# A change to a kernel

A Trainium2 kernel in raw Bass for eight cores. Each change is traced through the code before it is run; then its result is given, and at the end why.

## The inputs

From the reference program:

~~~python
kernel_name = 'mk_seq_preln_d1_jaxref_1024_e7882f'
def setup_inputs(seed: int = 0):
    np.random.seed(seed)
    _w = jnp.asarray
    def _L0_attn_setup():
        import jax, jax.numpy as jnp
        import numpy as np
        import math
        EMBED_DIM = 1024
        NUM_HEADS = 16
        NUM_KV_HEADS = 16
        DEPTH = 12
        HEAD_DIM = EMBED_DIM // NUM_HEADS // 2
        LAMBDA_INIT = 0.8 - 0.6 * math.exp(-0.3 * DEPTH)
        EPS = 1e-05
        THETA = 0.0001
        def rope(q):
            b, s, h, d = q.shape
            pos = jnp.arange(s, dtype=jnp.float32)[:, None]
            freq = 1.0 / THETA ** (2.0 * jnp.arange(d // 2, dtype=jnp.float32) / d)
            ang = pos * freq
            cos = jnp.cos(ang)[None, :, None, :].astype(q.dtype)
            sin = jnp.sin(ang)[None, :, None, :].astype(q.dtype)
            qr = q.reshape(b, s, h, d // 2, 2)
            q0, q1 = (qr[..., 0], qr[..., 1])
            out = jnp.stack([q0 * cos - q1 * sin, q0 * sin + q1 * cos], axis=-1)
            return out.reshape(q.shape)
        key = jax.random.key(seed)
        ks = jax.random.split(key, 10)
        d = EMBED_DIM
        sd = 1.0 / math.sqrt(d)
        return {'x': jax.random.normal(ks[0], (1, 2048, d), dtype=jnp.float32), 'Wq': jax.random.normal(ks[1], (d, d), dtype=jnp.float32) * sd, 'Wk': jax.random.normal(ks[2], (d, d), dtype=jnp.float32) * sd, 'Wv': jax.random.normal(ks[3], (d, d), dtype=jnp.float32) * sd, 'Wo': jax.random.normal(ks[4], (d, d), dtype=jnp.float32) * sd, 'lambda_q1': jax.random.normal(ks[5], (HEAD_DIM,), dtype=jnp.float32) * 0.1, 'lambda_k1': jax.random.normal(ks[6], (HEAD_DIM,), dtype=jnp.float32) * 0.1, 'lambda_q2': jax.random.normal(ks[7], (HEAD_DIM,), dtype=jnp.float32) * 0.1, 'lambda_k2': jax.random.normal(ks[8], (HEAD_DIM,), dtype=jnp.float32) * 0.1, 'subln_g': jnp.ones((2 * HEAD_DIM,), dtype=jnp.float32)}
    _L0_attn_in = _L0_attn_setup()
    def _L0_ffn_setup():
        import jax, jax.numpy as jnp
        import numpy as np
        B, S, D, E = (4, 4096, 1024, 8)
        key = jax.random.key(seed)
        ks = jax.random.split(key, 6)
        scale = 1.0 / np.sqrt(D)
        return {'tokens': jax.random.normal(ks[0], (B, S, D), dtype=jnp.float32), 'gate_w': jax.random.normal(ks[1], (D, E), dtype=jnp.float32) * scale, 'w0': jax.random.normal(ks[2], (D, D), dtype=jnp.float32) * scale, 'b0': jax.random.normal(ks[3], (D,), dtype=jnp.float32) * 0.01, 'w1': jax.random.normal(ks[4], (D, D), dtype=jnp.float32) * scale, 'b1': jax.random.normal(ks[5], (D,), dtype=jnp.float32) * 0.01}
    _L0_ffn_in = _L0_ffn_setup()
    _d = {
        "L0_attn_x": _L0_attn_in["x"],
        "L0_attn_Wq": _L0_attn_in["Wq"],
        "L0_attn_Wk": _L0_attn_in["Wk"],
        "L0_attn_Wv": _L0_attn_in["Wv"],
        "L0_attn_Wo": _L0_attn_in["Wo"],
        "L0_attn_lambda_q1": _L0_attn_in["lambda_q1"],
        "L0_attn_lambda_k1": _L0_attn_in["lambda_k1"],
        "L0_attn_lambda_q2": _L0_attn_in["lambda_q2"],
        "L0_attn_lambda_k2": _L0_attn_in["lambda_k2"],
        "L0_attn_subln_g": _L0_attn_in["subln_g"],
        "L0_ffn_gate_w": _L0_ffn_in["gate_w"],
        "L0_ffn_w0": _L0_ffn_in["w0"],
        "L0_ffn_b0": _L0_ffn_in["b0"],
        "L0_ffn_w1": _L0_ffn_in["w1"],
        "L0_ffn_b1": _L0_ffn_in["b1"],
    }
    _x0 = _d["L0_attn_x"]
    _d["L0_attn_x"] = jax.random.normal(jax.random.fold_in(jax.random.key(seed), 1), (4, 4096, 1024), dtype=_x0.dtype)
    del _x0
    return _d
~~~

## The kernel

This version passes the check below. Parts that the changes do not touch are left out, as marked.

~~~python
import numpy as np
import ml_dtypes
import concourse.bass as bass
import concourse.mybir as mybir
from concourse.bass_utils import run_bass_kernel_spmd
from contextlib import ExitStack
F32 = mybir.dt.float32
BF16 = mybir.dt.bfloat16
I32 = mybir.dt.int32
AF = mybir.ActivationFunctionType
ALU = mybir.AluOpType
AX = mybir.AxisListType
B, S, D = 4, 4096, 1024
QT = 2048
NT = 32
NCH = 8
LAMBDA_INIT = 0.8 - 0.6 * float(np.exp(-3.6))
EPS = 1e-5
SCALE = float(1.0 / np.sqrt(32.0))
NU = 32
US = 2 * NT
NTL = NU * US
RING = 12
GROUP = 4
XB = 8
BURSTS = (2, 4, 7)
CUTS = (0, 3, 6, NCH)
NORM_STEP = 25
ROOT_STEP = 20
ROOT_BITS = float(0x5F3759DF)
class Count:
    def __init__(self):
        self.n = 0
    def up(self, by=1):
        self.n += by
        return self.n
def unit_order():
    order = [(p, qc) for p in range(4) for qc in range(3)]
    order += [(p, qc) for qc in range(2) for p in (4, 5)]
    order += [(p, qc) for qc in range(2) for p in (6, 7)]
    order += [(p, 2) for p in range(4, 8)]
    order += [(p, 3) for p in range(8)]
    return order
ORDER = unit_order()
FRESH = [u == 0 or ORDER[u][0] != ORDER[u - 1][0] for u in range(32)]
TAIL_AT = (19 * 8, 19 * 8 + 34, 19 * 8 + 68)
CHUNK_AT = {19: 0, 23: 1, 27: 2}
def unit(u):
    return ORDER[u]
def load_number(u):
    return sum(FRESH[:u + 1]) - 1
def last_unit(n):
    return max(u for u in range(NU) if load_number(u) == n)
def key_seq(u, m):
    return 2 * load_number(u) + m
def key_end(ks):
    return (2 * last_unit(ks // 2) + ks % 2 + 1) * NT
def value_seq(u):
    return load_number(u)
def value_end(vs):
    return (2 * last_unit(vs) + 2) * NT
def chunk_stored(qc, b, u):
    return 16 * sum(1 for v in range(u + 1) if ORDER[v][1] == qc and v % 2 == b)
def norm_of(u):
    if u < 15 and u % 5 in (1, 2, 3):
        return (u // 5 + 1, u % 5 - 1)
    return None
def side_of(u, k):
    g = 8 * u + k
# ... lines 70 to 79 left out
    return ()
def burst_of(u, ls):
    slot, r = ls // 8, ls % 8
    places = (3, 4, 7) if slot == 3 and norm_of(u) else BURSTS
    return (slot, places.index(r)) if u < NU and r in places else (None, None)
def tail_slot(u, k):
    for c in range(3):
        if 0 <= 8 * u + k - TAIL_AT[c] < 34:
            return c, 8 * u + k - TAIL_AT[c]
    return None, None
def tail_of(c, s):
    if s < 8:
# ... lines 92 to 101 left out
    return ()
def part_of(u, ls):
    slot, b = burst_of(u, ls)
    labels = side_of(u, slot) if slot is not None else ()
    if len(labels) == 1:
        return labels[0], CUTS[b], CUTS[b + 1]
    if len(labels) == 2:
        c, s = tail_slot(u, slot)
        n = 3 * (s - 9) + b
        if n < 16:
# ... lines 112 to 114 left out
            return ("g", c, t), 4 * n - 8, 4 * n - 4
    return None, 0, 0
def value_order():
    values, sums, k, g = [], [], 0, 0
    for i in range(NTL + US):
        u, ls = i // US, i % US
        busy = part_of(u, ls)[0]
        due, group = [], None
        if not busy and g < NTL // GROUP and i >= GROUP * g + GROUP + 1:
            group = g
# ... lines 125 to 134 left out
def last_labels():
    order = []
    for t in range(4):
        order += [("e", 3, 0, t, 0), ("e", 3, 0, t, 1)]
        if t < 3:
            order.append(("g", 3, t))
        if t == 2:
            order.append(("g", 3, 3))
    return order + [("e", 3, 1, t, h) for t in range(4) for h in range(2)]
LAST = last_labels()
LAST_OUT = [("wo", 3, t, h) for t in range(4) for h in range(2)]
def use_numbers():
    use, rot = {}, {}
    def add(label):
        use[label] = len(use)
        if label[0] in "kq" and label[-1] == 1:
            rot[label[:3]] = len(rot)
# ... lines 152 to 167 left out
    first = len(use)
    for u in range(NU + 1):
        for ls in range(US):
            if ls == NORM_STEP and norm_of(u):
                add(("n",) + norm_of(u))
            label, lo, hi = part_of(u, ls)
            if label and lo == 0:
                add(label)
# ... lines 176 to 179 left out
USE, ROT, FIRST_MAIN, FIRST_END = use_numbers()
VALUES, SUMS = value_order()
def stored_all(kind, q, b):
    return 32 * sum(1 for k, r in ROT.items() if k[:2] == (kind, q) and r % 2 == b)
def square_set(q, ev):
    if q == 0:
        return ((0, None), (0, ("n", 0, 0)), (1, None))[ev]
    return ((0, ("n", 0, 1) if q == 1 else ("n", q - 1, 2)),
            (1, ("n", 0, 2) if q == 1 else ("n", q - 1, 1)),
            (0, ("n", q, 0)))[ev]
def build_program():
    nc = bass.Bass("TRN2", target_bir_lowering=False)
    def din(name, shape, dt=F32):
        return nc.dram_tensor(name, shape, dt, kind="ExternalInput").ap()
    def dint(name, shape, dt=BF16):
        return nc.dram_tensor(name, shape, dt, kind="Internal").ap()
# ... lines 196 to 204 left out
    b1_d = din("b1", [1, D])
    gvec_d = din("gvec", [128, 1])
    lamv_d = din("lamv", [1, 128])
    cos_d = din("cosT", [128, S], BF16)
# ... lines 209 to 213 left out
    out_d = nc.dram_tensor("out", [QT, D], F32, kind="ExternalOutput").ap()
# ... lines 215 to 220 left out
    def sem(name):
        return st.enter_context(nc.semaphore(name))
    def sb(scope, name, shape, dt):
        return scope.enter_context(nc.sbuf_tensor(name, shape, dt))
    def ps(scope, name, shape, dt):
        return scope.enter_context(nc.psum_tensor(name, shape, dt))
# ... lines 227 to 242 left out
    s_pe = sem("s_pe")
    s_re = sem("s_re")
    s_rt = sem("s_rt")
    s_sqt = sem("s_sqt")
    s_sqv = sem("s_sqv")
    s_kst = [[sem(f"s_kst{q}_{b}") for b in range(2)] for q in range(4)]
    s_qst = [[sem(f"s_qst{q}_{b}") for b in range(2)] for q in range(4)]
    s_vst = [[sem(f"s_vst{q}_{b}") for b in range(2)] for q in range(4)]
    s_mp = sem("s_mp")
    s_ml = sem("s_ml")
    s_ms = sem("s_ms")
    s_mr = sem("s_mr")
    s_mst = sem("s_mst")
    s_kz = sem("s_kz")
    s_kld = [sem(f"s_kld{i}") for i in range(3)]
    s_qld = [sem(f"s_qld{i}") for i in range(3)]
    s_vld = [sem(f"s_vld{i}") for i in range(2)]
    s_smm = sem("s_smm")
    s_se = sem("s_se")
    s_satt = sem("s_satt")
    s_zb = sem("s_zb")
    s_xy = sem("s_xy")
    s_zf = sem("s_zf")
    s_can = sem("s_can")
    s_ast = [[sem(f"s_ast{i}_{b}") for b in range(2)] for i in range(4)]
    s_w2 = sem("s_w2")
    s_atl = sem("s_atl")
    s_x1l = [sem(f"s_x1l{i}") for i in range(4)]
    s_r2 = sem("s_r2")
    s_h2 = sem("s_h2")
    s_h2t = sem("s_h2t")
    s_g1 = sem("s_g1")
    s_g2 = sem("s_g2")
    s_ge = sem("s_ge")
    s_sil = sem("s_sil")
    s_y = sem("s_y")
    s_tt = sem("s_tt")
    s_te = sem("s_te")
    s_fin = [sem(f"s_fin{i}") for i in range(4)]
    s_out = [sem(f"s_out{i}") for i in range(4)]
    s_dv = sem("s_dv")
    identb = sb(st, "identb_s", [128, 128], BF16)
    identf = sb(st, "identf_s", [128, 128], F32)
    ones32 = sb(st, "ones32_s", [128, 32], BF16)
    blk8 = sb(st, "blk8_s", [128, 32], BF16)
    ones8 = sb(st, "ones8", [8, 512], BF16)
    gvec = sb(st, "gvec_s", [128, 1], F32)
    gg = sb(st, "gg_s", [128, 1], F32)
    lamv = sb(st, "lamv_s", [128, 128], F32)
    lamp = sb(st, "lamp", [128, 64], F32)
    lamr = sb(st, "lamr", [128, 8], F32)
    lamneg = sb(st, "lamneg", [128, 1], F32)
    mx = sb(st, "mx", [32, 16], F32)
    red = sb(st, "red", [128, 1], F32)
    mv = sb(st, "mv", [128, 16], F32)
    bst = sb(st, "bst", [128, 24], F32)
    rst = sb(st, "rst", [128, 16], F32)
    rsp = sb(st, "rsp", [128, 32], F32)
    Kb = [sb(st, f"Kb{i}", [128, S], BF16) for i in range(3)]
    xvs = ExitStack()
# ... lines 303 to 311 left out
    zq = sb(st, "zq", [128, 16], F32)
    zm = sb(st, "zm", [128, 16], F32)
    zl = sb(st, "zl", [128, 16], F32)
    zi = sb(st, "zi", [128, 16], F32)
    zrep = zt
    hbs = ExitStack()
# ... lines 318 to 380 left out
    PRO_BANKS = (psP, psX, psY, psZ, pr[0], pr[1])
    OUT_BANKS = (psX, psY, psZ, psP, pn[0], pn[1], pn[2], pn[3])
    END_BANKS = (psZ, psP, pn[0], pn[1], pn[2], pn[3])
    def bank_of(label):
        k = USE[label]
        if k < FIRST_MAIN:
            return PRO_BANKS[k % 6]
        if k < FIRST_END:
            return psP
        if label in LAST_OUT:
            return OUT_BANKS[LAST_OUT.index(label)]
        return END_BANKS[LAST.index(label) % 6]
    def taken_before(label):
        k = USE[label]
        if k < FIRST_MAIN:
            return max(k - 5, 0)
        if k < FIRST_END:
            return k
        n = LAST.index(label)
        return USE[LAST_OUT[2 + n] if n < 6 else LAST[n - 6]] + 1
    def tanh_of(c, e, t):
        return h2[t % 2] if c < 3 or t < 2 else h2f[t % 2]
    hT_v = hT.rearrange("p (c t) -> p c t", c=NCH)
    attn_v = attn_s.rearrange("(g p) t -> p g t", p=128)
    def sync_program(sp):
        def load_tile(t):
            if t >= XB:
                sp.wait_ge(s_h, t - XB + 1)
            sp.dma_start(out=xb[t % XB][:, :], in_=x_d[t * 128:(t + 1) * 128, :]
                         ).then_inc(s_xld[t % XB], 16)
# ... lines 411 to 414 left out
        for dst, src in ((identf, identf_d), (ones32, ones32_d),
                         (blk8, blk8_d), (gvec, gvec_d)):
            sp.dma_start(out=dst[:, :], in_=src[:, :]).then_inc(s_cst, 16)
        sp.dma_start(out=lamv[:, :], in_=lamv_d[0:1, :].partition_broadcast(128)).then_inc(s_cst, 16)
# ... lines 419 to 442 left out
        def load_values(u):
            vs, p = value_seq(u), unit(u)[0]
            for i in range(2):
                sp.wait_ge(s_vst[p // 2][i], 128)
            if vs >= 2:
                sp.wait_ge(s_satt, value_end(vs - 2))
            sp.dma_start(out=Vb[vs % 2][:, :], in_=V_s[p, :, :]).then_inc(s_vld[vs % 2], 16)
# ... lines 450 to 465 left out
        def load_shifts(u):
            p = unit(u)[0]
            q, b = p // 2, u % 3
            sp.wait_ge(s_mst, 16 * (q + 1))
            for m in range(2):
                for hd in range(2):
                    m8 = 4 * (p % 2) + 2 * hd + m
                    sp.dma_start(out=Qb[b][m][64 * hd + 32:64 * hd + 33, :],
                                 in_=M_s[q, m8:m8 + 1, :]).then_inc(s_qld[b], 16)
        def load_chunk(c):
            n = NCH if c < 3 else NCH - 1
            for b in range(2):
                sp.wait_ge(s_ast[c][b], chunk_stored(c, b, NU - 1 if c < 3 else NU - 2))
            if c == 0:
                sp.wait_ge(s_w2, 16)
# ... lines 481 to 484 left out
            for t in range(4):
# ... lines 486 to 488 left out
                sp.dma_start(out=x1[t][:, :], in_=x_d[r:r + 128, :]).then_inc(s_x1l[t], 16)
        for u in range(NU):
            new = FRESH[u]
            if new:
# ... lines 493 to 510 left out
    def tensor_program(te):
        te.wait_ge(s_idb, 16)
        def open_use(label):
            if taken_before(label) > 0:
                te.wait_ge(s_pe, taken_before(label))
            return bank_of(label)
# ... lines 517 to 538 left out
        def norms(q, ev):
            bank = open_use(("n", q, ev))
            sq = (sqA, sqB)[square_set(q, ev)[0]]
            c0 = 4 if ev == 1 else 0
            te.wait_ge(s_sqv, ROT[("q", q, 3) if ev == 2 else ("k", q, c0 + 3)] + 1)
            for j in range(4):
                mm = te.matmul(bank[32 * j:32 * j + 32, :], blk8[:, :], sq[j][:, :],
                               start=True, stop=True, tile_position=(0, 32 * j),
                               skip_group_check=True)
            mm.then_inc(s_pu, 1)
# ... lines 549 to 624 left out
        def out_proj(label, lo, hi):
            _, c, t, h = label
            bank = open_use(label) if lo == 0 else bank_of(label)
            if lo == 0:
                te.wait_ge(s_w2, 16 * 6)
                te.wait_ge(s_atl, 16 * (c + 1))
            for cc in range(lo, hi):
                mm = te.matmul(bank[:, :], attT[:, cc * 512 + t * 128:cc * 512 + t * 128 + 128],
                               wo[:, cc * D + h * 512:cc * D + h * 512 + 512],
                               start=(cc == 0), stop=(cc == NCH - 1), skip_group_check=True)
            if hi == NCH:
                mm.then_inc(s_pu, 1)
        def turn_h2(label, lo, hi):
            _, c, t, a = label
            bank = open_use(label) if lo == 0 else bank_of(label)
            if lo == 0:
                te.wait_ge(s_h2, 4 * c + t + 1)
            for j in range(lo // 2, hi // 2):
                f = (4 * a + j) * 128
                mm = te.transpose(bank[:, j * 128:j * 128 + 128], h2[t % 2][:, f:f + 128], identf[:, :])
            if hi == NCH:
                mm.then_inc(s_pu, 1)
# ... lines 647 to 659 left out
        def expert(label, lo, hi):
            _, c, e, t, h = label
            bank = open_use(label) if lo == 0 else bank_of(label)
            if lo == 0:
                te.wait_ge(s_h2t, 8 * c + 2 * t + 2)
            for cc in range(lo, hi):
                mm = te.matmul(bank[:, :], h2T[t][:, cc * 128:cc * 128 + 128],
                               wT[e][:, cc * D + h * 512:cc * D + h * 512 + 512],
                               start=(cc == 0), stop=(cc == NCH - 1), skip_group_check=True)
            if hi == NCH:
                mm.then_inc(s_pu, 1)
        def side(label, lo, hi):
            kind = label[0]
            if kind in "kqv":
                project(label, lo, hi)
            elif kind == "wo":
                out_proj(label, lo, hi)
            elif kind == "t":
                turn_h2(label, lo, hi)
            elif kind == "g":
                gate(label, lo, hi)
            else:
                expert(label, lo, hi)
        for i in range(NTL + US):
            u, ls = i // US, i % US
            if i < NTL:
                score_tile(i)
            if SUMS[i] is not None:
                sum_tiles(SUMS[i])
            for k in VALUES[i]:
                value_tile(k)
            if u < NU and ls == NORM_STEP and norm_of(u):
                norms(norm_of(u)[0], norm_of(u)[1])
            label, lo, hi = part_of(u, ls)
            if label:
                side(label, lo, hi)
        def last_proj(t, h, lo, hi):
            bank = bank_of(("wo", 3, t, h))
            for cc in range(lo, hi):
                mm = te.matmul(bank[:, :], attT[:, cc * 512 + t * 128:cc * 512 + t * 128 + 128],
                               wo[:, cc * D + h * 512:cc * D + h * 512 + 512],
                               start=(cc == 0), stop=(cc == NCH - 1), skip_group_check=True)
            return mm
        def turn_last(t):
            te.wait_ge(s_h2, 12 + t + 1)
            for a, bank in ((0, psX), (1, psY)):
                if t == 0:
                    te.wait_ge(s_pe, USE[("wo", 3, 0, a)] + 1)
                else:
                    te.wait_ge(s_te, 2 * (t - 1) + a + 1)
                for j in range(4):
                    f = (4 * a + j) * 128
                    mm = te.transpose(bank[:, j * 128:j * 128 + 128], h2[t % 2][:, f:f + 128],
                                      identf[:, :])
                mm.then_inc(s_tt, 1)
# ... lines 715 to 719 left out
        last_proj(1, 1, 0, NCH - 1)
        te.wait_ge(s_zf, 2 * NU)
        last_proj(1, 0, 0, NCH - 1)
        te.wait_ge(s_xy, 2 * NU)
        last_proj(0, 0, 0, NCH - 1)
        last_proj(0, 1, 0, NCH - 1)
        te.wait_ge(s_can, NU)
        for t in range(4):
            for h in range(2):
# ... lines 729 to 735 left out
    def vector_program(ve):
        dv = Count()
        def step(inst):
            inst.then_inc(s_dv, 1)
            ve.wait_ge(s_dv, dv.up())
        def inverse_root(y, x, a):
            step(ve.tensor_scalar(y.bitcast(I32), x.bitcast(I32), -0.5, ROOT_BITS, op0=ALU.mult,
                                  op1=ALU.add))
            for _ in range(3):
                step(ve.scalar_tensor_tensor(a, y, -0.5, y, op0=ALU.mult, op1=ALU.mult))
                step(ve.tensor_tensor(a, a, x, op=ALU.mult))
                step(ve.scalar_tensor_tensor(y, a, 1.5, y, op0=ALU.add, op1=ALU.mult))
        ve.memset(ones8[:, :], 1.0)
        def lambda_products():
            ve.wait_ge(s_cst, 80)
            ve.tensor_scalar(gg[:, :], gvec[:, :], float(1.0 - LAMBDA_INIT), None, op0=ALU.mult)
            ve.tensor_tensor(lamp[:, 0:32], lamv[:, 0:32], lamv[:, 32:64], op=ALU.mult)
            step(ve.tensor_tensor(lamp[:, 32:64], lamv[:, 64:96], lamv[:, 96:128], op=ALU.mult))
            ve.reduce_sum(lamr[:, 0:1], lamp[:, 0:32], axis=AX.X)
            ve.reduce_sum(lamr[:, 1:2], lamp[:, 32:64], axis=AX.X).then_inc(s_lam, 1)
        def lambda_weight():
            ve.wait_ge(s_lam, 2)
            step(ve.tensor_tensor(lamr[:, 4:5], lamr[:, 2:3], lamr[:, 3:4], op=ALU.subtract))
            step(ve.tensor_scalar(lamneg[:, :], lamr[:, 4:5], float(LAMBDA_INIT), -1.0, op0=ALU.add,
                                  op1=ALU.mult))
        def stats(t):
            a, o = t % XB, 2 * (t % XB)
            b0 = 12 * (t % 2)
            ve.wait_ge(s_xld[a], 16 * (t // XB + 1))
            ve.bn_stats(bst[:, b0:b0 + 6], xb[a][:, 0:512])
            step(ve.bn_stats(bst[:, b0 + 6:b0 + 12], xb[a][:, 512:1024]))
            step(ve.bn_aggr(mv[:, o:o + 2], bst[:, b0:b0 + 12]))
            ve.tensor_scalar(rsp[:, a:a + 1], mv[:, o + 1:o + 2], float(EPS), None, op0=ALU.add
                             ).then_inc(s_var, 1)
        def shift(t):
            a, o = t % XB, 2 * (t % XB)
            ve.wait_ge(s_rstd, t + 1)
            ve.tensor_scalar(rsp[:, 16 + a:17 + a], mv[:, o:o + 1], rsp[:, 8 + a:9 + a], -1.0,
                             op0=ALU.mult, op1=ALU.mult).then_inc(s_nmr, 1)
        def rotate(label):
# ... lines 776 to 790 left out
        def keep_values(label):
            _, q, vt = label
            ve.wait_ge(s_pu, USE[label] + 1)
            if vt >= 2:
                ve.wait_ge(s_vst[q][vt % 2], 16 * (vt // 2))
            elif q >= 1:
                ve.wait_ge(s_vst[q - 1][vt % 2], 128)
            ve.tensor_copy(vst[vt % 2][:, :], bank_of(label)[:, :]).then_inc(s_pe, 1)
        def largest(q, ev):
            label = ("n", q, ev)
            ve.wait_ge(s_pu, USE[label] + 1)
            ve.reduce_max(red[:, :], bank_of(label)[:, :], axis=AX.X).then_inc(s_pe, 1)
            ve.wait_ge(s_pe, USE[label] + 1)
            for j in range(4):
                i = ve.tensor_copy(mx[:, 4 * ev + j:4 * ev + j + 1], red[32 * j:32 * j + 32, :])
            step(i)
        def shift_product():
            ve.reduce_max(mx[:, 12:13], mx[:, 0:8], axis=AX.X)
            step(ve.reduce_max(mx[:, 13:14], mx[:, 8:12], axis=AX.X))
            ve.tensor_tensor(mx[:, 14:15], mx[:, 12:13], mx[:, 13:14], op=ALU.mult).then_inc(s_mp, 1)
        def shift_row(q):
            ve.wait_ge(s_ms, q + 1)
            if q >= 1:
                ve.wait_ge(s_mst, 16 * q)
            ve.tensor_scalar(mrow[:, :], ones8[:, :], mx[0:8, 15:16], -1.0, op0=ALU.mult,
                             op1=ALU.mult).then_inc(s_mr, 1)
        for t in range(3):
# ... lines 818 to 845 left out
        def take_sums(n):
            if n % 2 == 0 and n >= 2:
                ve.wait_ge(s_can, n // 2)
            ve.wait_ge(s_zb, (n + 1) * NT // GROUP)
            ve.transpose(zt[:, :], psZ[:, :]).then_inc(s_zf, 1)
            ve.wait_ge(s_zf, n + 1)
        def take_values(n):
            ve.wait_ge(s_satt, (n + 1) * NT)
            step(ve.tensor_copy(xs[:, :], psX[:, :]))
            ve.tensor_tensor(asum[:, :], xs[:, :], psY[:, :], op=ALU.add).then_inc(s_xy, 1)
        def invert():
            zt3 = zt.rearrange("p (b r) -> p b r", r=32)
            step(ve.tensor_tensor(zr[0:64, :], zt3[0:64, :, 0], zt3[64:128, :, 0], op=ALU.add))
            step(ve.reciprocal(zr[0:64, :], zr[0:64, :]))
            for part in range(4):
                h0 = 32 * (part // 2)
                i = ve.tensor_copy(zq[32 * part:32 * part + 32, :], zr[h0:h0 + 32, :])
            step(i)
        def spread(small):
            step(ve.transpose(zrep.rearrange("p (b r) -> p b r", r=32)[:, :, :],
                              small[:, :].unsqueeze(2).to_broadcast([128, 16, 32])))
        def first_map(u):
            ve.wait_ge(s_xy, 2 * u + 1)
            step(ve.tensor_tensor(t1[u % 2][:, :], asum[:, :], zrep[:, :], op=ALU.mult))
        def second_map(u):
            ve.wait_ge(s_xy, 2 * u + 2)
            step(ve.tensor_tensor(xs[:, :], asum[:, :], zrep[:, :], op=ALU.mult))
            step(ve.scalar_tensor_tensor(t1[u % 2][:, :], xs[:, :], lamneg[:, 0:1], t1[u % 2][:, :],
                                         op0=ALU.mult, op1=ALU.add))
        def turn_squares(u):
            step(ve.tensor_tensor(xs[:, :], t1[u % 2][:, :], t1[u % 2][:, :], op=ALU.mult))
            step(ve.transpose(zt[:, :], xs[:, :]))
        def mean_square():
            step(ve.reduce_sum(zp[:, :], zt.rearrange("p (b r) -> p b r", r=32)[:, :, :], axis=AX.X))
            for g in range(4):
                h0 = 64 * (g // 2)
                step(ve.tensor_tensor(zm[32 * g:32 * g + 32, :], zp[h0:h0 + 32, :],
                                      zp[h0 + 32:h0 + 64, :], op=ALU.add))
            step(ve.tensor_scalar(zm[:, :], zm[:, :], 1.0 / 64, float(EPS), op0=ALU.mult, op1=ALU.add))
        def finish_unit(u):
            spread(zi)
            if u >= 2:
                p, qc = unit(u - 2)
                ve.wait_ge(s_ast[qc][u % 2], chunk_stored(qc, u % 2, u - 2))
            dst = anbuf[u % 2][:, :]
            if u == NU - 1:
                ve.wait_ge(s_pu, USE[("wo", 2, 3, 1)] + 1)
                dst = attT[:, (NCH - 1) * 512:NCH * 512]
            ve.scalar_tensor_tensor(dst, t1[u % 2][:, :], gg[:, 0:1], zrep[:, :],
                                    op0=ALU.mult, op1=ALU.mult).then_inc(s_can, 1)
        def add_residual(label):
            _, c, t, h = label
            ve.wait_ge(s_pu, USE[label] + 1)
            ve.wait_ge(s_x1l[t], 16 * (c + 1))
            ve.tensor_tensor(x1[t][:, h * 512:h * 512 + 512], bank_of(label)[:, :],
                             x1[t][:, h * 512:h * 512 + 512], op=ALU.add).then_inc(s_pe, 1)
        def keep_turned(label):
            _, c, t, a = label
            ve.wait_ge(s_pu, USE[label] + 1)
            if 4 * c + t >= 2:
                ve.wait_ge(s_h2t, 2 * (4 * c + t - 2) + a + 1)
            ve.tensor_copy(h2f[t % 2][:, a * 512:a * 512 + 512], bank_of(label)[:, :]
                           ).then_inc(s_pe, 1)
        def keep_logits(label):
            _, c, t = label
            ve.wait_ge(s_pu, USE[label] + 1)
            ve.tensor_copy(lg[:, 8 * t:8 * t + 8], bank_of(label)[:, 0:8]).then_inc(s_pe, 1)
        def keep_expert(label):
            _, c, e, t, h = label
            ve.wait_ge(s_pu, USE[label] + 1)
            if e == 0 and c >= 1 and h == 0:
                ve.wait_ge(s_out[t], 16 * c)
            if e == 1:
                ve.wait_ge(s_y, 8 * c + t + 1)
            ve.tensor_tensor(zb[t][:, h * 512:h * 512 + 512], bank_of(label)[:, :],
                             bbc[e][:, h * 512:h * 512 + 512], op=ALU.add).then_inc(s_pe, 1)
# ... lines 922 to 935 left out
        def stats2(c, t):
            ve.wait_ge(s_pe, USE[("wo", c, t, 1)] + 1)
            ve.bn_stats(bst[:, 0:6], x1[t][:, 0:512])
            step(ve.bn_stats(bst[:, 6:12], x1[t][:, 512:1024]))
            step(ve.bn_aggr(mv[:, 2 * t:2 * t + 2], bst[:, 0:12]))
            if t == 3:
                step(ve.tensor_scalar(rst[:, 0:4], mv[:, 0:8].rearrange("p (t k) -> p t k", k=2)[:, :, 1],
                                      float(EPS), None, op0=ALU.add))
                inverse_root(rst[:, 4:8], rst[:, 0:4], rst[:, 8:12])
        def normalize2(c, t):
            if 4 * c + t >= 2:
                ct = (c, t - 2) if t >= 2 else (c - 1, t + 2)
                ve.wait_ge(s_pu, USE[("t", ct[0], ct[1], 1)] + 1)
            ve.tensor_scalar(h2[t % 2][:, :], x1[t][:, :], mv[:, 2 * t:2 * t + 1], rst[:, 4 + t:5 + t],
                             op0=ALU.subtract, op1=ALU.mult).then_inc(s_h2, 1)
        def first_choice(c):
# ... lines 952 to 967 left out
        def gate_factors(c):
            ve.wait_ge(s_ge, 2 * c + 2)
            step(ve.reduce_sum(gs[:, 20:24], lgd.rearrange("p (t e) -> p t e", e=8)[:, :, :], axis=AX.X))
            step(ve.reciprocal(gs[:, 24:28], gs[:, 20:24]))
            ve.scalar_tensor_tensor(gs[:, 32:36], gs[:, 4:8], 0.5, gs[:, 24:28], op0=ALU.mult,
                                    op1=ALU.mult)
            step(ve.tensor_tensor(gs[:, 28:32], gs[:, 12:16], gs[:, 40:44], op=ALU.mult))
            step(ve.scalar_tensor_tensor(gs[:, 36:40], gs[:, 28:32], 0.5, gs[:, 24:28], op0=ALU.mult,
                                         op1=ALU.mult))
        def mix(c, e, t):
            ve.wait_ge(s_sil, 8 * c + 4 * e + t + 1)
            step(ve.scalar_tensor_tensor(zb[t][:, :], tanh_of(c, e, t)[:, :], 1.0, zb[t][:, :],
                                         op0=ALU.add, op1=ALU.mult))
        def add_expert(c, e, t):
            dst = (x1[t], zb[t])[e]
            ve.scalar_tensor_tensor(dst[:, :], zb[t][:, :], gs[:, 32 + 4 * e + t:33 + 4 * e + t],
                                    x1[t][:, :], op0=ALU.mult, op1=ALU.add).then_inc(s_y, 1)
# ... lines 985 to 1004 left out
        for i in range(NTL + US):
            u, ls = i // US, i % US
            if ls == 1 and u >= 1:
                take_sums(2 * u - 1)
            if ls == 33 and u < NU:
                take_sums(2 * u)
            if ls == 3 and u >= 1:
                take_values(2 * u - 1)
            if ls == 35 and u < NU:
                take_values(2 * u)
            label, lo, hi = part_of(u, ls)
            if label and hi == NCH:
                take(label)
            slot, b = burst_of(u, ls)
            if b == 2 and tail_slot(u, slot)[0] is not None:
                after(*tail_slot(u, slot))
            if (ls == 8 and u >= 1) or (ls == 40 and u < NU):
                invert()
                spread(zq)
            if ls == 8 and u >= 1:
                second_map(u - 1)
            if ls == 16 and u >= 1:
                turn_squares(u - 1)
                mean_square()
            if ls == ROOT_STEP and u >= 1:
                inverse_root(zi[:, :], zm[:, :], zl[:, :])
            if ls == 40 and u < NU:
                first_map(u)
            if u < NU and ls == NORM_STEP and norm_of(u):
                largest(norm_of(u)[0], norm_of(u)[1])
                if norm_of(u)[1] == 2:
                    shift_product()
            if ls == 28 and u >= 1:
                finish_unit(u - 1)
            if ls == 31 and u < NU and norm_of(u) and norm_of(u)[1] == 2:
                shift_row(norm_of(u)[0])
        def stats_last(t):
            ve.wait_ge(s_pe, USE[("wo", 3, t, 1)] + 1)
            ve.bn_stats(bst[:, 0:6], x1[t][:, 0:512])
            step(ve.bn_stats(bst[:, 6:12], x1[t][:, 512:1024]))
            step(ve.bn_aggr(mv[:, 2 * t:2 * t + 2], bst[:, 0:12]))
            step(ve.tensor_scalar(rst[:, t:t + 1], mv[:, 2 * t + 1:2 * t + 2], float(EPS), None,
                                  op0=ALU.add))
            inverse_root(rst[:, 4 + t:5 + t], rst[:, t:t + 1], rst[:, 8 + t:9 + t])
            ve.tensor_scalar(rst[:, 12 + t:13 + t], mv[:, 2 * t:2 * t + 1], rst[:, 4 + t:5 + t], -1.0,
                             op0=ALU.mult, op1=ALU.mult).then_inc(s_r2, 1)
        def add_half(t, h):
            ve.wait_ge(s_sil, 28 + 2 * t + h + 1)
            f = slice(h * 512, h * 512 + 512)
            step(ve.scalar_tensor_tensor(zb[t][:, f], tanh_of(3, 1, t)[:, f], 1.0, zb[t][:, f],
                                         op0=ALU.add, op1=ALU.mult))
            ve.scalar_tensor_tensor(zb[t][:, f], zb[t][:, f], gs[:, 36 + t:37 + t], x1[t][:, f],
                                    op0=ALU.mult, op1=ALU.add).then_inc(s_y, 1)
        for t in range(4):
            take(("wo", 3, t, 0))
            take(("wo", 3, t, 1))
            stats_last(t)
        for label in LAST:
            take(label)
            if label == ("g", 3, 3):
                first_choice(3)
            if label == ("e", 3, 0, 3, 1):
                gate_factors(3)
                for t in range(2):
                    mix(3, 0, t)
                    add_expert(3, 0, t)
            if label[0] == "e" and label[2] == 1:
                t, h = label[3], label[4]
                if h == 0 and t >= 1:
# ... lines 1074 to 1080 left out
    def scalar_program(sc):
        def lambda_exps():
            sc.wait_ge(s_lam, 1)
            sc.activation(lamr[:, 2:3], lamr[:, 0:1], AF.Exp)
            sc.activation(lamr[:, 3:4], lamr[:, 1:2], AF.Exp).then_inc(s_lam, 1)
        def rstd(t):
            a = t % XB
            sc.wait_ge(s_var, t + 1)
            sc.activation(rsp[:, 24 + a:25 + a], rsp[:, a:a + 1], AF.Ln).then_inc(s_lnl, 1)
            sc.wait_ge(s_lnl, t + 1)
            sc.activation(rsp[:, 8 + a:9 + a], rsp[:, 24 + a:25 + a], AF.Exp, scale=-0.5
                          ).then_inc(s_rstd, 1)
        def normalize(t):
            a, b = t % XB, t % 2
            sc.wait_ge(s_nmr, t + 1)
            if t >= 2:
                sc.wait_ge(s_tr, t - 1)
            sc.activation(hb[b][:, :], xb[a][:, :], AF.Identity, bias=rsp[:, 16 + a:17 + a],
                          scale=rsp[:, 8 + a:9 + a]).then_inc(s_h, 1)
        def keep_turned(t):
            sc.wait_ge(s_tr, t + 1)
            sc.copy(hT_v[:, :, t * 128:(t + 1) * 128],
                    trb[t % 2].rearrange("p (c f) -> p c f", c=NCH)[:, :, :]).then_inc(s_ht, 1)
        rstd(0)
        rstd(1)
        for t in range(NT):
            normalize(t)
            if t >= 1:
                keep_turned(t - 1)
            if t + 2 < NT:
                rstd(t + 2)
            if t == 5:
                lambda_exps()
        keep_turned(NT - 1)
        def shift_root(q):
            sc.wait_ge(s_mp, q + 1)
            sc.activation(mx[:, 14:15], mx[:, 14:15], AF.Ln).then_inc(s_ml, 1)
            sc.wait_ge(s_ml, q + 1)
            sc.activation(mx[:, 15:16], mx[:, 14:15], AF.Exp, scale=0.5).then_inc(s_ms, 1)
        def gate_exp(c):
            sc.wait_ge(s_g1, c + 1)
            sc.activation(lgd[:, :], lgd[:, :], AF.Exp).then_inc(s_ge, 1)
            sc.wait_ge(s_g2, c + 1)
            sc.activation(gs[:, 40:44], gs[:, 16:20], AF.Exp).then_inc(s_ge, 1)
        def tanh_half(c, e, t):
            sc.wait_ge(s_pe, USE[("e", c, e, t, 1)] + 1)
            if c == 3:
                sc.wait_ge(s_h2t, 32)
            elif e == 0 and t < 2:
                sc.wait_ge(s_pu, USE[("t", c, t + 2, 1)] + 1)
            else:
                sc.wait_ge(s_y, 8 * c + 4 * e + t - 1)
            sc.activation(tanh_of(c, e, t)[:, :], zb[t][:, :], AF.Tanh, scale=0.5).then_inc(s_sil, 1)
        def between(c, s):
            if s == 16:
                gate_exp(c)
            if s in (17, 19, 21, 23):
                tanh_half(c, 0, (s - 17) // 2)
            if s in (26, 28, 30, 32):
                tanh_half(c, 1, (s - 26) // 2)
        shift_root(0)
        sc.wait_ge(s_pe, FIRST_MAIN)
        for i in range(NTL + US):
            u, ls = i // US, i % US
            p, r = i % 2, i % RING
            if i < NTL:
                sc.wait_ge(s_smm, i + 1)
                if i >= RING and (i - RING) % GROUP == 0:
                    sc.wait_ge(s_zb, (i - RING) // GROUP + 1)
                    sc.wait_ge(s_satt, i - RING + GROUP)
                sc.activation(pt[:, r * 1024:r * 1024 + 1024], psS[:, p * 1024:p * 1024 + 1024],
                              AF.Exp, scale=SCALE).then_inc(s_se, 1)
            if ls == 29 and u < NU and norm_of(u) and norm_of(u)[1] == 2:
                shift_root(norm_of(u)[0])
            slot, b = burst_of(u, ls)
            if b == 1 and tail_slot(u, slot)[0] is not None:
                between(*tail_slot(u, slot))
        def normalize_last(t):
            sc.wait_ge(s_r2, t + 1)
            if t < 2:
                sc.wait_ge(s_y, 20 + t + 3)
            else:
                sc.wait_ge(s_tt, 2 * (t - 2) + 2)
            sc.activation(h2[t % 2][:, :], x1[t][:, :], AF.Identity, bias=rst[:, 12 + t:13 + t],
                          scale=rst[:, 4 + t:5 + t]).then_inc(s_h2, 1)
        def keep_last(t):
            for a, bank in ((0, psX), (1, psY)):
                sc.wait_ge(s_tt, 2 * t + a + 1)
                sc.wait_ge(s_h2t, 2 * (12 + t - 2) + a + 1)
                sc.copy(h2f[t % 2][:, a * 512:a * 512 + 512], bank[:, :]).then_inc(s_te, 1)
        def tanh_last(t, h):
            f = slice(h * 512, h * 512 + 512)
            sc.wait_ge(s_pe, USE[("e", 3, 1, t, h)] + 1)
            sc.wait_ge(s_y, (25, 26, 27, 30)[t])
            sc.activation(tanh_of(3, 1, t)[:, f], zb[t][:, f], AF.Tanh, scale=0.5).then_inc(s_sil, 1)
        for t in range(4):
            normalize_last(t)
            keep_last(t)
        gate_exp(3)
        for t in range(4):
            tanh_half(3, 0, t)
        for t in range(4):
            for h in range(2):
                tanh_last(t, h)
    def gpsimd_program(gp):
        def load_weight(kind, q):
            dst, src, done = {"k": (wk, wk_d, s_wk), "q": (wq, wq_d, s_wq), "v": (wv, wv_d, s_wv)}[kind]
            if q >= 1:
                last = {"k": ("k", q - 1, 7, 1), "q": ("q", q - 1, 3, 1), "v": ("v", q - 1, 15)}
                gp.wait_ge(s_pu, USE[last[kind]] + 1)
            gp.dma_start(out=dst.rearrange("p (c f) -> p c f", c=NCH)[:, :, :],
                         in_=src.rearrange("(c p) f -> p c f", p=128)[:, :, q * 256:q * 256 + 256]
                         ).then_inc(done, 16)
        for kind in "kqv":
            load_weight(kind, 0)
        for b in range(3):
            gp.memset(Kb[b][:, :], 1.0)
            for m in range(2):
                i = gp.memset(Qb[b][m][:, :], 0.0)
        i.then_inc(s_kz, 1)
        stored = [None, None]
        def rotate(kind, q, c):
            r = ROT[(kind, q, c)]
            b = r % 2
            done = (s_kst if kind == "k" else s_qst)[q][b]
            gp.wait_ge(s_pe, USE[(kind, q, c, 1)] + 1)
            if stored[b] is not None:
                gp.wait_ge(stored[b][0], stored[b][1])
            gp.tensor_tensor(Est[b][:, :], tec[:, :], tos[:, :], op=ALU.subtract).then_inc(s_re, 1)
# ... lines 1210 to 1213 left out
            for e, src in ((0, Est[b]), (1, Ost[b])):
                gp.dma_start(out=dram[q, e, :, c * 512:c * 512 + 512], in_=src[:, :]
                             ).then_inc(done, 16)
            n = stored[b][1] if stored[b] is not None and stored[b][0] is done else 0
            stored[b] = (done, n + 32)
            ev = 2 if kind == "q" else c // 4
# ... lines 1220 to 1227 left out
        def store_values(q, vt):
            b = vt % 2
            gp.wait_ge(s_pe, USE[("v", q, vt)] + 1)
            gp.dma_start(out=V_s.rearrange("r p f -> p r f")[:, 2 * q:2 * q + 2, vt * 256:vt * 256 + 256],
                         in_=vst[b].rearrange("p (r f) -> p r f", r=2)[:, :, :]
                         ).then_inc(s_vst[q][b], 16)
        def store_row(q):
            gp.wait_ge(s_mr, q + 1)
            gp.dma_start(out=M_s[q, :, :], in_=mrow[:, :]).then_inc(s_mst, 16)
# ... lines 1237 to 1245 left out
        def store_unit(u):
            p, qc = unit(u)
            gp.wait_ge(s_can, u + 1)
            gp.dma_start(out=attn_s[p * 128:(p + 1) * 128, qc * 512:qc * 512 + 512],
                         in_=anbuf[u % 2][:, :]).then_inc(s_ast[qc][u % 2], 16)
# ... lines 1251 to 1264 left out
        def cast_turned(c, t, a):
            if c < 3:
                gp.wait_ge(s_pe, USE[("t", c, t, a)] + 1)
            else:
                gp.wait_ge(s_te, 2 * t + a + 1)
            if c >= 1 and a == 0:
                gp.wait_ge(s_pu, USE[("e", c - 1, 1, t, 1)] + 1)
            gp.tensor_copy(h2T[t][:, a * 512:a * 512 + 512], h2f[t % 2][:, a * 512:a * 512 + 512]
                           ).then_inc(s_h2t, 1)
        def store_out(c, t):
            r = c * 512 + t * 128
            gp.wait_ge(s_y, 8 * c + 4 + t + 1)
            gp.dma_start(out=out_d[r:r + 128, :], in_=zb[t][:, :]).then_inc(s_out[t], 16)
        for u in range(NU + 1):
            for slot in range(8):
                for label in side_of(u, slot) if u < NU else ():
                    if label[0] in "kq" and label[3] == 1:
                        rotate(label[0], label[1], label[2])
                    if label[0] == "v":
                        store_values(label[1], label[2])
                    if label[0] == "t":
                        cast_turned(label[1], label[2], label[3])
                if slot == 3 and 1 <= u < NU:
                    store_unit(u - 1)
                if slot == 4 and u < NU and norm_of(u) and norm_of(u)[1] == 2:
                    store_row(norm_of(u)[0])
                c, s = tail_slot(u, slot)
# ... lines 1292 to 1303 left out
        def _(sync):
            sync_program(sync)
        @block.tensor
        def _(tensor):
            tensor_program(tensor)
        @block.vector
        def _(vector):
            vector_program(vector)
        @block.scalar
        def _(scalar):
            scalar_program(scalar)
        @block.gpsimd
        def _(gpsimd):
            gpsimd_program(gpsimd)
    st.close()
    return nc
def _rope_tables():
    d = 32
    e = (2.0 * np.arange(d // 2, dtype=np.float32) / np.float32(d)).astype(np.float32)
    freq = (np.float32(1.0) / (np.float32(0.0001) ** e)).astype(np.float32)
    pos = np.arange(S, dtype=np.float32)[:, None]
    ang = (pos * freq[None, :]).astype(np.float32)
    return np.cos(ang).astype(np.float32), np.sin(ang).astype(np.float32)
def _quads(w):
    v = w.reshape(D, 4, 8, 16, 2).transpose(0, 1, 4, 2, 3)
    return np.ascontiguousarray(v.reshape(D, D))
_NC_CACHE = {}
def kernel(L0_attn_x, L0_attn_Wq, L0_attn_Wk, L0_attn_Wv, L0_attn_Wo,
           L0_attn_lambda_q1, L0_attn_lambda_k1, L0_attn_lambda_q2, L0_attn_lambda_k2,
           L0_attn_subln_g, L0_ffn_gate_w, L0_ffn_w0, L0_ffn_b0, L0_ffn_w1, L0_ffn_b1):
    def f32(a):
        return np.ascontiguousarray(np.asarray(a, dtype=np.float32))
# ... lines 1336 to 1340 left out
    shared = {
# ... lines 1342 to 1345 left out
        "gvec": np.tile(f32(L0_attn_subln_g), 2).reshape(128, 1), "lamv": lamv,
        "identb": ident.astype(ml_dtypes.bfloat16), "identf": ident,
        "ones32": np.ones((128, 32), dtype=np.float32).astype(ml_dtypes.bfloat16),
        "blk8": np.tile(np.kron(np.eye(8, dtype=np.float32), np.ones((16, 1), dtype=np.float32)),
# ... lines 1350 to 1355 left out
    for core in range(8):
# ... lines 1357 to 1361 left out
        m["cosT"] = np.ascontiguousarray(np.tile(cosT[order].T, (8, 1))).astype(ml_dtypes.bfloat16)
        m["sinT"] = np.ascontiguousarray(np.tile(sinT[order].T, (8, 1))).astype(ml_dtypes.bfloat16)
# ... lines 1364 to 1371 left out
~~~

## The check

Each version is built for the chip and then run in the instruction-level simulator with its race detector on. The run must end, and the outputs must be finite and agree with the reference within bounds. A version can fail by a data race, a semaphore race, a deadlock, NaN or inf, wrong values, a read of memory that it has not written, or a refusal by the build. The simulator fills memory that was never written with NaN and refuses most reads of bytes that still belong to an earlier tile.

## Change 1, to the kernel above

~~~diff
--- before.py
+++ after.py
@@ -263,11 +263,16 @@
     s_zb = sem("s_zb")
     s_xy = sem("s_xy")
     s_zf = sem("s_zf")
+    s_cu = sem("s_cu")
+    s_cl = sem("s_cl")
+    s_cr = sem("s_cr")
     s_can = sem("s_can")
     s_ast = [[sem(f"s_ast{i}_{b}") for b in range(2)] for i in range(4)]
     s_w2 = sem("s_w2")
     s_atl = sem("s_atl")
     s_x1l = [sem(f"s_x1l{i}") for i in range(4)]
+    s_v2 = sem("s_v2")
+    s_l2 = sem("s_l2")
     s_r2 = sem("s_r2")
     s_h2 = sem("s_h2")
     s_h2t = sem("s_h2t")
@@ -276,6 +281,7 @@
     s_ge = sem("s_ge")
     s_sil = sem("s_sil")
     s_y = sem("s_y")
+    s_nm = sem("s_nm")
     s_tt = sem("s_tt")
     s_te = sem("s_te")
     s_fin = [sem(f"s_fin{i}") for i in range(4)]
@@ -875,14 +881,20 @@
         def turn_squares(u):
             step(ve.tensor_tensor(xs[:, :], t1[u % 2][:, :], t1[u % 2][:, :], op=ALU.mult))
             step(ve.transpose(zt[:, :], xs[:, :]))
-        def mean_square():
+        def mean_square(u):
             step(ve.reduce_sum(zp[:, :], zt.rearrange("p (b r) -> p b r", r=32)[:, :, :], axis=AX.X))
             for g in range(4):
                 h0 = 64 * (g // 2)
                 step(ve.tensor_tensor(zm[32 * g:32 * g + 32, :], zp[h0:h0 + 32, :],
                                       zp[h0 + 32:h0 + 64, :], op=ALU.add))
-            step(ve.tensor_scalar(zm[:, :], zm[:, :], 1.0 / 64, float(EPS), op0=ALU.mult, op1=ALU.add))
+            i = ve.tensor_scalar(zm[:, :], zm[:, :], 1.0 / 64, float(EPS), op0=ALU.mult, op1=ALU.add)
+            if u < NU - 1:
+                step(i)
+            else:
+                i.then_inc(s_cu, 1)
         def finish_unit(u):
+            if u == NU - 1:
+                ve.wait_ge(s_cr, 1)
             spread(zi)
             if u >= 2:
                 p, qc = unit(u - 2)
@@ -1025,8 +1037,8 @@
                 second_map(u - 1)
             if ls == 16 and u >= 1:
                 turn_squares(u - 1)
-                mean_square()
-            if ls == ROOT_STEP and u >= 1:
+                mean_square(u - 1)
+            if ls == ROOT_STEP and 1 <= u < NU:
                 inverse_root(zi[:, :], zm[:, :], zl[:, :])
             if ls == 40 and u < NU:
                 first_map(u)
@@ -1043,11 +1055,8 @@
             ve.bn_stats(bst[:, 0:6], x1[t][:, 0:512])
             step(ve.bn_stats(bst[:, 6:12], x1[t][:, 512:1024]))
             step(ve.bn_aggr(mv[:, 2 * t:2 * t + 2], bst[:, 0:12]))
-            step(ve.tensor_scalar(rst[:, t:t + 1], mv[:, 2 * t + 1:2 * t + 2], float(EPS), None,
-                                  op0=ALU.add))
-            inverse_root(rst[:, 4 + t:5 + t], rst[:, t:t + 1], rst[:, 8 + t:9 + t])
-            ve.tensor_scalar(rst[:, 12 + t:13 + t], mv[:, 2 * t:2 * t + 1], rst[:, 4 + t:5 + t], -1.0,
-                             op0=ALU.mult, op1=ALU.mult).then_inc(s_r2, 1)
+            ve.tensor_scalar(rst[:, t:t + 1], mv[:, 2 * t + 1:2 * t + 2], float(EPS), None, op0=ALU.add
+                             ).then_inc(s_v2, 1)
         def add_half(t, h):
             ve.wait_ge(s_sil, 28 + 2 * t + h + 1)
             f = slice(h * 512, h * 512 + 512)
@@ -1117,6 +1126,12 @@
             sc.activation(mx[:, 14:15], mx[:, 14:15], AF.Ln).then_inc(s_ml, 1)
             sc.wait_ge(s_ml, q + 1)
             sc.activation(mx[:, 15:16], mx[:, 14:15], AF.Exp, scale=0.5).then_inc(s_ms, 1)
+        def last_root():
+            sc.activation(zl[:, 0:1], gvec[:, :], AF.Ln, scale=0.0, bias=1.0)
+            sc.wait_ge(s_cu, 1)
+            sc.activation(zl[:, :], zm[:, :], AF.Ln).then_inc(s_cl, 1)
+            sc.wait_ge(s_cl, 1)
+            sc.activation(zi[:, :], zl[:, :], AF.Exp, scale=-0.5).then_inc(s_cr, 1)
         def gate_exp(c):
             sc.wait_ge(s_g1, c + 1)
             sc.activation(lgd[:, :], lgd[:, :], AF.Exp).then_inc(s_ge, 1)
@@ -1156,7 +1171,18 @@
             if b == 1 and tail_slot(u, slot)[0] is not None:
                 between(*tail_slot(u, slot))
         def normalize_last(t):
+            sc.wait_ge(s_v2, t + 1)
+            sc.activation(rst[:, 8 + t:9 + t], rst[:, t:t + 1], AF.Ln).then_inc(s_l2, 1)
+            sc.activation(mv[:, 8 + t:9 + t], mv[:, 2 * t:2 * t + 1], AF.Identity, scale=-1.0
+                          ).then_inc(s_nm, 1)
+            sc.wait_ge(s_l2, t + 1)
+            sc.activation(rst[:, 4 + t:5 + t], rst[:, 8 + t:9 + t], AF.Exp, scale=-0.5
+                          ).then_inc(s_r2, 1)
             sc.wait_ge(s_r2, t + 1)
+            sc.wait_ge(s_nm, 2 * t + 1)
+            sc.activation(rst[:, 12 + t:13 + t], mv[:, 8 + t:9 + t], AF.Identity,
+                          scale=rst[:, 4 + t:5 + t]).then_inc(s_nm, 1)
+            sc.wait_ge(s_nm, 2 * t + 2)
             if t < 2:
                 sc.wait_ge(s_y, 20 + t + 3)
             else:
@@ -1176,6 +1202,7 @@
         for t in range(4):
             normalize_last(t)
             keep_last(t)
+        sc.activation(zl[:, 0:1], zi[:, 0:1], AF.Tanh)
         gate_exp(3)
         for t in range(4):
             tanh_half(3, 0, t)
~~~

### Trace

1. The diff, hunk by hunk.
   - Semaphores: `s_cu`, `s_cl`, `s_cr`, `s_v2`, `s_l2` and `s_nm` are added.
   - `mean_square(u)`: it takes the unit number. For u = 31 its last instruction increments `s_cu` instead of passing through `step`.
   - `finish_unit(u)`: for u = 31 it first waits `s_cr >= 1`, then reads `zi` through `spread`.
   - Vector main loop: it calls `mean_square(u - 1)`, and `inverse_root(zi, zm, zl)` now runs only for 1 <= u < 32.
   - `stats_last(t)`: it loses the vector inverse root and the product in `rst` columns 12 to 15. It ends with an increment of `s_v2` on `rst[:, t:t + 1]`.
   - `last_root()`: a new function in `scalar_program` (Ln into `zl`, Exp into `zi`, touching `s_cu`, `s_cl`, `s_cr`).
   - `normalize_last(t)`: it gains Ln, a negation of the mean into `mv` column 8 + t, Exp into `rst` column 4 + t, and a scaled product into `rst` column 12 + t.
   - Scalar tail: a one-column Tanh from `zi` into `zl` before `gate_exp(3)`.

2. Semaphore budget. The printed declarations from `s_pe` to `s_dv` come to well under 150 with their lists expanded (8 each for `s_kst`, `s_qst`, `s_vst` and `s_ast`). The Trainium skill's overview gives 256 per NeuronCore. Some declarations are left out, so the total cannot be formed, but six more is a small growth. No space is added, since every new operand lies in an existing tensor.

3. `mean_square(u)` by hand. The loop runs i from 0 to NTL + US - 1, so u goes from 0 to 32.
   - At u = 1, ls = 16, the call is `mean_square(0)`. Since 0 < 31, the `step` form runs, as before.
   - At u = 16 the argument is 15, and the same holds.
   - At u = 32 the argument is 31, and `i.then_inc(s_cu, 1)` runs. `s_cu` becomes 1, once in the whole program.
   - Could the missing `step` upset the `s_dv` counts? `dv.up()` is called only inside `step`, which also attaches the increment, so both sides skip together. The counts stay aligned.
   - Does a later vector instruction read `zm` without a wait? At u = 32 the old reader was `inverse_root`, now excluded by `1 <= u < NU`. No printed vector line after that reads `zm`, so nothing is unordered there.

4. Who then writes `zi` for unit 31? At u = 1 to 31, ls = 20, `inverse_root(zi[:, :], zm[:, :], zl[:, :])` serves units 0 to 30. At u = 32 the only intended producer is `last_root`, whose line is `sc.activation(zi[:, :], zl[:, :], AF.Exp, scale=-0.5).then_inc(s_cr, 1)`.

5. The wait. At u = 32, ls = 28, the vector loop reaches `finish_unit(31)`, where `if u == NU - 1: ve.wait_ge(s_cr, 1)` holds. `s_cr` starts at 0 and needs one increment. The only line that increments `s_cr` is inside `last_root`, so the question is where `last_root` is called.

6. Search for the call in the scalar program.
   - After the prologue come `shift_root(0)` and `sc.wait_ge(s_pe, FIRST_MAIN)`.
   - The main loop contains the exponentials, `shift_root(norm_of(u)[0])` at ls = 29, and `between(*tail_slot(u, slot))`.
   - `between` calls `gate_exp` and `tanh_half` only.
   - After the loop come the definitions of `normalize_last`, `keep_last` and `tanh_last`, then the loop of `normalize_last(t)` and `keep_last(t)`, the added Tanh, `gate_exp(3)`, the `tanh_half` loop and the `tanh_last` loop.
   - None of these calls `last_root()`.

7. Could the call lie in an unprinted line? `scalar_program` is printed from its `def` to the start of `gpsimd_program` with no gap. `last_root` is a local name there, so no other engine's function can call it. The hunk offsets agree with this: `-1117 +1126` is +9, six lines are added, `-1156 +1171` is +15, eleven more are added, and `-1176 +1202` is +26. No unlisted inserted line fits between them. The function is dead code, and neither its Ln of `gvec` nor its Exp is ever issued.

8. Consequence, run forward. At u = 32, ls = 16, `s_cu` reaches 1 and nobody waits on it. At ls = 28 the vector stream stops at `s_cr >= 1` with `s_cr` = 0. The skill's ScalarE and VectorE queues are in order, and the wait stands in the vector instruction stream, so `stats_last`, the loop over `LAST` and all else after it never issue.
   - `s_can` stays at 31, because the increment to 32 is on the product in `finish_unit(31)`.
   - TensorE stops at `te.wait_ge(s_can, NU)` before the last projections.
   - ScalarE reaches `normalize_last(0)` and stops at `sc.wait_ge(s_v2, 1)`, since `s_v2` comes from `stats_last(0)`.
   - GpSimd's `cast_turned` for c = 3 waits on `s_te`, which comes from `keep_last` behind the same stop.
   - No engine can raise `s_cr`, so the wait never clears.

9. Remaining places, briefly. In `normalize_last`, the Ln, the Exp on `s_l2`, the mean negation and the product on `s_nm` follow in order. For t = 0 `s_nm` goes 1 then 2, and for t = 3 it goes 7 then 8, matching `2 * t + 1` and `2 * t + 2`. `mv` columns 8 to 11 lie within the 16-wide tensor, and printed `stats_last` and `stats2` touch only columns 0 to 7. Operands are SBUF with a per-partition `scale`, which the skill's ScalarE page allows. The counts would meet, but the code is never reached past its first wait.

10. Could another failure be met earlier? Before ls = 28 of u = 32 the executed changes are the `s_cu` increment and the omitted `inverse_root`. Neither adds an access. The added Tanh stands behind `normalize_last(3)`, so it is not executed. The budgets of step 2 aside, a refusal at build would most likely come from an illegal operand in an emitted instruction. The emitted ones are ordinary Ln, Exp, Identity and Tanh on SBUF columns, while the constant `bias=1.0` occurs only in the uncalled function.

11. Weighing. One fault is certain on every schedule: `s_cr` has a waiter and no emitted increment, because `last_root` is defined and never called. It is met before any of the other added scalar code. The forecast is a hang, with VectorE held at `finish_unit(31)` and TensorE, ScalarE and GpSimd behind it.

Verdict before the run: it deadlocks (chance of passing: 2 in 100).

### Result

The version deadlocked.

~~~text
DeadlockException: Deadlock detected!
simulate(): machine quiescent with 5 timeline(s) still parked — deadlock:
  Core 0: DVE is stuck at I-34632 (EventSemaphore, just before kernel.py:871): s_cr (Sem177) is 0 and must be >= 1. Nothing found on this core adds to it.
  Core 0: PE is stuck at I-30095 (EventSemaphore, just before kernel.py:705): s_can (Sem178) is 31 and must be >= 32. DVE I-34637 (TensorScalarPtr, kernel.py:906) would add 1, but comes 5 instructions after I-34632, where DVE is stuck.
  Core 0: ACT is stuck at I-40319 (EventSemaphore, just before kernel.py:1175): s_v2 (Sem193) is 0 and must be >= 1. DVE I-34650 (TensorScalarPtr, kernel.py:1058) would add 1, but comes 18 instructions after I-34632, where DVE is stuck; 3 more instructions would add to it.
  Core 0: PL is stuck at I-41384 (EventSemaphore, just before kernel.py:1299): s_te (Sem205) is 0 and must be >= 1. ACT I-40332 (TensorCopy, kernel.py:1196) would add 1, but comes 13 instructions after I-40319, where ACT is stuck; 7 more instructions would add to it.
  Core 0: SP is stuck at I-1089 (EventSemaphore, just before kernel.py:512): s_y (Sem202) is 24 and must be >= 29. DVE I-34744 (TensorScalarPtr, kernel.py:995) would add 1, but comes 112 instructions after I-34632, where DVE is stuck; 11 more instructions would add to it.
~~~

## Trying a fix

Steps 6 to 8 found it: DVE's stop on `s_cr` (0, must be >= 1) is `finish_unit(31)`'s wait, and `last_root()` is never called. PE, ACT, PL and SP stand behind DVE. A repair can issue `last_root()`, and must then do so before `normalize_last(0)`, whose `s_v2` wait depends on `finish_unit(31)`.

~~~diff
--- before.py
+++ after.py
@@ -1200,4 +1200,5 @@
             sc.wait_ge(s_y, (25, 26, 27, 30)[t])
             sc.activation(tanh_of(3, 1, t)[:, f], zb[t][:, f], AF.Tanh, scale=0.5).then_inc(s_sil, 1)
+        last_root()
         for t in range(4):
             normalize_last(t)
~~~

VectorE raises `s_cu` at u = 32, ls = 16, so `last_root()` after the scalar loop can raise `s_cr` before `finish_unit(31)` needs it. The new risk is the early write of `zl[:, 0:1]`: it must follow the vector root of u = 31. The last `s_satt` waits likely order that through `s_xy`. The constant `bias=1.0` is now built for the first time, and the formerly unreached tail now runs. Its counts met in step 9, so a pass is expected. Chance of passing: 85 in 100.

The patched version failed with a data race.

~~~text
RaceCondition: Single-core race (core 0)
WRITE(zl) without proper synchronization with prior op WRITE(zl) which is Activation instruction #2217, but this WRITE is only synchronized with Activation instructions through #2216.
Prior Instruction I-40319 : ACT Activation out=[dt.float32@zl_set:[[16, 128], [1, 1]]] in=[dt.float32@gvec_s_set:[[1, 128], [1, 1]], 1, 0, 0] func=ActivationFunctionType.Ln 
Current Instruction I-40321 : ACT Activation out=[dt.float32@zl_set:[[16, 128], [1, 16]]] in=[dt.float32@zm_set:[[16, 128], [1, 16]], 0, 1, 0] func=ActivationFunctionType.Ln  update:S[s_cl]++1
~~~

### A second try, on top of the first

The first fault is gone: the run passes DVE's wait and `last_root()` issues, so a fault hidden in the uncalled function now shows. I-40319 is its Ln of `gvec` into `zl[:, 0:1]`; I-40321 is its Ln of `zm` into `zl[:, :]`, which overlaps column 0. Between them stands only `sc.wait_ge(s_cu, 1)`, which VectorE raises and which says nothing of I-40319. That matches the message: the write is synchronized only through #2216, one short of #2217. Change 1 wrote both lines. A repair can give the first Ln a completion count and make ScalarE wait for it. `s_cl` serves: the first Ln takes it to 1, the second to 2, and the Exp must then wait for 2. The tail Tanh also writes column 0, but `s_cl` orders it after the second Ln.

~~~diff
--- before.py
+++ after.py
@@ -1128,8 +1128,9 @@
             sc.activation(mx[:, 15:16], mx[:, 14:15], AF.Exp, scale=0.5).then_inc(s_ms, 1)
         def last_root():
-            sc.activation(zl[:, 0:1], gvec[:, :], AF.Ln, scale=0.0, bias=1.0)
+            sc.activation(zl[:, 0:1], gvec[:, :], AF.Ln, scale=0.0, bias=1.0).then_inc(s_cl, 1)
+            sc.wait_ge(s_cl, 1)
             sc.wait_ge(s_cu, 1)
             sc.activation(zl[:, :], zm[:, :], AF.Ln).then_inc(s_cl, 1)
-            sc.wait_ge(s_cl, 1)
+            sc.wait_ge(s_cl, 2)
             sc.activation(zi[:, :], zl[:, :], AF.Exp, scale=-0.5).then_inc(s_cr, 1)
         def gate_exp(c):
~~~

The second Ln now issues only after the first has landed, and the Exp waits for both, since `s_cl` has no other user. No wait lacks its increment: 1 and 2 both come from ScalarE itself. What remains is the tail, which has not run yet. Its Tanh reads `zi` and writes `zl`, ordered after the Exp by `s_cr`, VectorE and `s_v2`. The `rst` and `mv` columns each have a wait before their next use, so a pass is likely. Chance of passing: 87 in 100.

The patched version passed the check.

The run confirms both edits together in the simulator; the patched version was not run on a chip. The patch cures: the call supplies the count that DVE awaits, and the two Lns are ordered. "the run passes DVE's wait" is false: the first try stopped at I-40321, before the Exp that raises `s_cr`. Waiting on `s_cl` after `s_cu` would also do. The first forecast's `s_xy` order guessed at left-out lines.

## Why change 1 failed

The deciding rule is in the code: a wait needs an emitted increment, and a Python function that is never called emits no instruction. Before the change, the vector engine ran `inverse_root(zi[:, :], zm[:, :], zl[:, :])` at u = 32 as well, so unit 31 needed no such wait.

A chip would hang too: the Trainium skill's page on debugging hangs lists unsatisfiable semaphore waits as a cause. No chip was run.

The second rule is the race detector's, as its message shows: two ScalarE writes of the same bytes need an order that a completed count supplies, and the order of issue is not accepted as one. Before the change no Ln wrote `zl`. Its printed writes were those of `inverse_root`, each passed through `step`, which waits for the instruction just issued.

The trace in hindsight. The forecast was right. Steps 5 and 6 decided it: the wait on `s_cr` was matched to its only increment, and a search of the scalar program found no call. Step 7 closed the doubt about unprinted lines; its offsets recount to +9, +15 and +26.

The trace did not name SP, which parked on `s_y`. It also did not weigh the order inside `last_root`: step 7 set the function aside as dead code, and step 9 followed only `normalize_last`. The race between its two writes of `zl` therefore showed only once the function was called, and the first try's forecast missed it as well.

The first run settled steps 2 and 10, since the program was built and ran to the stop. The counts in step 9 were first exercised to the end by the patched version, which passed.

To carry over. When a change moves work to another engine behind a new semaphore, check that the new producer function is actually called, not only defined, and that its increment is emitted for every wait added. Then read the body of the uncalled function as if it ran: two activations that write the same bytes need a counted wait, directly or through another engine, or an explicit drain that orders them, although both run on ScalarE.
